# A change to a kernel

A Trainium2 kernel in raw Bass. Each change is traced through the code before it is run; then its result is given, and at the end why.

## The inputs

From the reference program:

~~~python
kernel_name = 'mk_xattn_ffn_d1_seqx_r4_fa3e8d'
~~~

The reference program's inputs, by name, type and shape:

~~~text
x: float32 [8, 256, 512]
fside_S2_0: float32 [256]
ctx_2048: float32 [8, 256, 512]
L0_xattn_k: float32 [32, 512]
L0_ffn_gate_w: float32 [8, 512]
L0_ffn_shared_wg: float32 [704, 512]
L0_ffn_shared_wu: float32 [704, 512]
L0_ffn_shared_wd: float32 [512, 704]
L0_ffn_exp_wg: float32 [8, 352, 512]
L0_ffn_exp_wu: float32 [8, 352, 512]
L0_ffn_exp_wd: float32 [8, 512, 352]
~~~

## The kernel

This version passes the check below. Parts that the changes do not touch are left out, as marked.

~~~python
from contextlib import ExitStack
import concourse.bass as bass
from concourse import mybir
ALU = mybir.AluOpType
ACT = mybir.ActivationFunctionType
AX_X = mybir.AxisListType.X
F32 = mybir.dt.float32
F16 = mybir.dt.float16
I32 = mybir.dt.int32
U32 = mybir.dt.uint32
P = 128
B, S, L = 8, 256, 512
NH = 8
H = S // NH
LB = L // P
HG = 8
G = H // HG
RG = HG * NH
TG = B * RG
Q = TG // P
T = B * S
COLS = B * NH * NH
E = 8
FF = 352
FK = -(-FF // P)
SFF = 704
SM = -(-SFF // P)
SFP = SM * P
SH_GU = LB * 2 * SFP
SH_W = SH_GU + SM * L
SH_PIECE = 1024
SH_PIECES = SH_W // SH_PIECE
EX_W = 2 * LB * FF + FK * L
EX_PARTS = 4
EX_PIECE = EX_W // EX_PARTS
TILES = 2 * T // P + E - 1
EROWS = T + P
TROWS = E * EROWS + P
RING = 4
EPS = 1e-5
ROUTE_SCALE = 2.5
WS = 256.0
SLOTS = -(-TILES // RING) * RING
CONST_W = 4 * P + 20 + SLOTS + Q + 1
KREV = L + P
def xattn_moe(nc, x, ctx, ctx_hidden, skip, krev, gate_w, shared_w, expert_w, consts, table0, zeros, out):
    scaled = nc.dram_tensor("scaled_filters", [H, KREV], F32).ap()
# ... lines 48 to 51 left out
    pair_rows = nc.dram_tensor("pair_rows", [TROWS, L], F32).ap()
    table = nc.dram_tensor("pair_table", [TROWS, 2], I32).ap()
    with ExitStack() as stack:
        def sb(name, shape, dt):
            return stack.enter_context(nc.sbuf_tensor(name, shape, dt))
        def sem(name):
            return stack.enter_context(nc.semaphore(name))
        ps = stack.enter_context(nc.psum_tensor("banks", [P, 8, 512], F32))
        arena = sb("arena", [P, E * EX_W], F32)
        place = [0]
        def carve(words):
            place[0] += words
            return arena[:, place[0] - words:place[0]]
        kv = [carve(LB * COLS) for _ in range(2)]
        kvh = [carve(LB * COLS // 2).bitcast(F16) for _ in range(2)]
        kvl = [carve(LB * COLS // 2).bitcast(F16) for _ in range(2)]
        prod = carve(LB * COLS)
        vT = [carve(LB * TG) for _ in range(2)]
        cT = [carve(LB * TG) for _ in range(2)]
        filt_raw = [carve(L) for _ in range(2)]
        fh = [carve(L // 2).bitcast(F16) for _ in range(2)]
        fl = [carve(L // 2).bitcast(F16) for _ in range(2)]
        ctx_tok = carve(Q * L).rearrange("p (q l) -> p q l", q=Q)
        x_tok2 = carve(Q * L).rearrange("p (q l) -> p q l", q=Q)
        filt_all = prod[0:H, 0:KREV]
        place[0] = E * EX_W - SH_W
        shared_gu = carve(SH_GU)
        shared_d = carve(SH_W - SH_GU)
        early_experts = (E * EX_W - SH_W) // EX_W
        gu_h, gu_l = shared_gu[:, 0:SH_GU // 2].bitcast(F16), shared_gu[:, SH_GU // 2:SH_GU].bitcast(F16)
        d_n = SH_W - SH_GU
        d_h, d_l = shared_d[:, 0:d_n // 2].bitcast(F16), shared_d[:, d_n // 2:d_n].bitcast(F16)
        experts = arena[:, :].bitcast(F16)
        x_tok = [sb(f"x_tok{i}", [P, Q, L], F32) for i in range(2)] + [x_tok2]
        normed = sb("normed", [P, Q, L], F32)
        mixT = sb("mixT", [P, LB * TG], F32)
        xfh = sb("xfh", [P, LB, TG], F16)
        xfl = sb("xfl", [P, LB, TG], F16)
        silu = sb("silu", [P, 512], F32)
        hm = sb("hm", [P, 512], F32)
        skipped = hm
        hTh = sb("hTh", [P, SM, TG], F16)
        hTl = sb("hTl", [P, SM, TG], F16)
        stages = sb("stages", [P, 2 * EX_PIECE], F32)
        stage = [stages[:, 0:EX_PIECE], stages[:, EX_PIECE:2 * EX_PIECE],
                 x_tok[1].rearrange("p q l -> p (q l)")[:, 0:EX_PIECE], mixT[:, 0:EX_PIECE]]
        kept = [stages[:, 0:Q * L].rearrange("p (q l) -> p q l", q=Q)] * 2 + [ctx_tok, normed]
        con = sb("con", [P, CONST_W], F32)
        ident, block8, before, ones = (con[:, i * P:(i + 1) * P] for i in range(4))
# ... lines 101 to 108 left out
        gate_raw = sb("gate_raw", [P, LB * E], F32)
        gate_h = sb("gate_h", [P, LB * E], F16)
# ... lines 111 to 151 left out
        small_in = sem("small_in")
# ... lines 153 to 155 left out
        filt_all_in = sem("filt_all_in")
        filt_scaled = sem("filt_scaled")
# ... lines 158 to 199 left out
        silu_ready = sem("silu_ready")
        hm_done = sem("hm_done")
        hh_ready = sem("hh_ready")
        hl_ready = sem("hl_ready")
# ... lines 204 to 206 left out
        shared_l = sem("shared_l")
        piece_l = sem("piece_l")
        gate_split_h = sem("gate_split_h")
# ... lines 210 to 225 left out
        GATE, UP = bank[4], bank[5]
# ... lines 227 to 242 left out
        for g in range(G):
            turn_order += [("out", g - 1), ("xf", g - 1), ("rank", g - 1)] if g > 0 else []
            turn_order += [("prep", g + 1)] if g < G - 1 else []
        turn_order += [("out", G - 1), ("xf", G - 1), ("rank", G - 1)]
        turn_read = [t for name, g in turn_order for t in turns_of(name, g)]
        def turn_bank(name, g, k):
            n = sum(len(list(turns_of(*w))) for w in turn_order[:turn_order.index((name, g))])
            return bank[6 + (n + k) % 2]
        def backwards(v):
            return bass.AP(v.tensor, v.offset + L - 1, [v.ap[0], [-1, L]])
        def heads(v):
            return v.rearrange("p (a r) -> p a r", r=RG)
        def pieces_after(m):
            return {1: [(3, 0), (3, 1)], 2: [(3, 2), (3, 3)], 3: [(4, 0), (4, 1)], SM - 1: [(4, 2), (4, 3)]}.get(m, [])
        block = stack.enter_context(nc.Block())
        @block.sync
        def _(sp):
            def load_filter(s, par):
                sp.dma_start(filt_raw[par], filters[bass.ds(s, 1), :, :].rearrange("o p l -> (o p) l")
                             ).then_inc(filt_in[par], 16)
            def next_filter(s, par):
                sp.wait_ge(fl_ready, s - 1)
                load_filter(s, par)
            def load_rows(dst, src, done):
                for b2 in range(2):
                    sp.dma_start(dst[b2 * RG:(b2 + 1) * RG, :, :],
                                 src.rearrange("(q t) r l -> t r q l", t=2)[b2]).then_inc(done, 16)
            def load_context(g):
                sp.wait_ge(skip_done, Q * g)
                load_rows(ctx_tok, ctx_rows[g], ctx_in[g])
            def load_hidden(g):
                sp.dma_start(cT[g % 2], ctx_hidden[g]).then_inc(cT_in[g], 16)
            def store(dst, src, done):
                for b2 in range(2):
                    sp.dma_start(dst.rearrange("(q t) r l -> t r q l", t=2)[b2],
                                 src[b2 * RG:(b2 + 1) * RG, :, :]).then_inc(done, 16)
            def load_shared(i, par):
                sp.dma_start(stage[par][:, 0:SH_PIECE], shared_w[:, bass.ds(i * SH_PIECE, SH_PIECE)]
                             ).then_inc(stage_in[par], 16)
            def next_shared(i, par):
                sp.wait_ge(shared_l, i - 1)
                load_shared(i, par)
            def load_piece(e, c):
                sp.dma_start(stage[c], expert_w[bass.ds(e, 1), :, c * EX_PIECE:(c + 1) * EX_PIECE]
                             .rearrange("e p n -> (e p) n")).then_inc(stage_in[c], 16)
            def load_expert(e):
                for c in range(EX_PARTS):
                    sp.wait_ge(piece_l, (e - 1) * EX_PARTS + c + 1)
                    load_piece(e, c)
            load_rows(x_tok[0], x_rows[0], x_in[0])
            sp.dma_start(con[:], consts).then_inc(const_in, 16)
            sp.dma_start(filt_all, krev).then_inc(filt_all_in, 16)
            load_hidden(0)
            sp.dma_start(skip_col[:], skip).then_inc(small_in, 16)
            sp.dma_start(gate_raw[:], gate_w).then_inc(small_in, 16)
            load_rows(ctx_tok, ctx_rows[0], ctx_in[0])
            sp.wait_ge(filt_scaled, 1)
            sp.dma_start(scaled, filt_all).then_inc(filt_stored, 16)
            sp.wait_ge(filt_stored, 16)
            load_filter(0, 0)
# ... lines 303 to 310 left out
            for g in range(G):
# ... lines 312 to 324 left out
                if g > 0:
                    if g == 1:
                        sp.wait_ge(shared_l, SH_PIECES)
                    elif g == 2:
                        sp.wait_ge(rows_sent, 16 * 2 * Q)
# ... lines 330 to 358 left out
            def load_tile(t, slot):
                r = sp.value_load(tile_row[0:1, bass.ds(t, 1)], min_val=0, max_val=TROWS - P)
                sp.dma_start(xg[slot], pair_rows[bass.ds(r, P), :]).then_inc(rows_in[slot], 16)
                sp.dma_start(ids[slot][:], table[bass.ds(r, P), :]).then_inc(ids_in[slot], 16)
            sp.wait_ge(tiles_ready, 1)
            sp.wait_ge(pads_sent, 16 * E)
# ... lines 365 to 382 left out
        def _(pool):
            def outer(s, h, g, par):
                v = heads(vT[g % 2])[:, :, bass.ds(h * NH, NH)]
                c = heads(cT[g % 2])[:, :, bass.ds(h * NH, NH)]
                shape = [P, LB * B, NH, NH]
                nc.gpsimd.tensor_tensor(kv[par].rearrange("p (a i j) -> p a i j", i=NH, j=NH),
                                        v[:, :, :, None].to_broadcast(shape), c[:, :, None, :].to_broadcast(shape),
                                        ALU.mult).then_inc(kv_ready, 1)
            def inverse_root(n):
                pool.wait_ge(var_ready, n + 1)
                nc.gpsimd.tensor_tensor(rstd[:], var_eps[:], minus_half, ALU.pow).then_inc(rstd_ready, 1)
            def send_pairs(g):
                pool.wait_ge(pair_ready, g + 1)
                if g < G - 1:
                    pool.wait_ge(rows_kept, 16 * (g + 1))
                for q in range(Q):
                    for k in range(2):
                        place = bass.IndirectOffsetOnAxis(ap=row[:, q, k:k + 1], axis=0)
                        nc.gpsimd.indirect_dma_start(out=pair_rows, out_offset=place, in_=kept[g][:, q, :],
                                                     in_offset=None).then_inc(rows_sent, 16)
                if g == G - 1:
                    for e in range(E):
                        place = bass.IndirectOffsetOnAxis(ap=pad_row[:, e:e + 1], axis=0)
                        nc.gpsimd.indirect_dma_start(out=pair_rows, out_offset=place, in_=normed[:, 0, :],
                                                     in_offset=None).then_inc(pads_sent, 16)
                for q in range(Q):
                    for k in range(2):
                        place = bass.IndirectOffsetOnAxis(ap=row[:, q, k:k + 1], axis=0)
                        nc.gpsimd.indirect_dma_start(out=table, out_offset=place, in_=pair[:, q, k, :],
                                                     in_offset=None).then_inc(pairs_stored, 16)
            def filter_low(s, par):
                pool.wait_ge(fh_ready, s + 1)
                nc.gpsimd.tensor_tensor(fl[par], backwards(filt_raw[par]), fh[par], ALU.subtract).then_inc(fl_ready, 1)
            def piece(i, par):
                at = i * SH_PIECE
                down_pieces = d_n // SH_PIECE
                if isinstance(i, int) and i < down_pieces:
                    low, high = (w[:, at:at + SH_PIECE] for w in (d_l, d_h))
                else:
                    low, high = (w[:, bass.ds((i - down_pieces) * SH_PIECE, SH_PIECE)] for w in (gu_l, gu_h))
                pool.wait_ge(piece_h, i + 1)
                nc.gpsimd.tensor_tensor(low, stage[par][:, 0:SH_PIECE], high, ALU.subtract).then_inc(shared_l, 1)
            pool.wait_ge(const_in, 16)
            inverse_root(0)
            pool.wait_ge(tokT_done, Q)
            pool.wait_ge(cT_in[0], 16)
            outer(0, 0, 0, 0)
            filter_low(0, 0)
            outer(1, 1, 0, 1)
            filter_low(1, 1)
            piece(0, 0)
            for g in range(G):
                s0 = g * HG
                pool.wait_ge(kvl_ready, s0 + 1)
                outer(s0 + 2, 2, g, 0)
                inverse_root(2 * g if g > 0 else 1)
                filter_low(s0 + 2, 0)
                if g == 0:
                    piece(1, 1)
                pool.wait_ge(kvl_ready, s0 + 2)
                outer(s0 + 3, 3, g, 1)
# ... lines 444 to 470 left out
            def add_tile(t, slot):
                pool.wait_ge(r_y, t + 1)
                if not isinstance(t, int) or t > 0:
                    pool.wait_ge(added, 16 * t)
                pool.sem_inc(pool_passed, 1)
                pool.wait_ge(base_stored, 32 * G)
                nc.gpsimd.indirect_dma_start(
                    out=out, out_offset=bass.IndirectOffsetOnAxis(ap=ids[slot][:, 0:1], axis=0),
                    in_=yg[slot], in_offset=None, compute_op=ALU.add).then_inc(added, 16)
# ... lines 480 to 486 left out
        def _(pe):
            turn = [0]
            def take():
                k = turn[0]
                turn[0] += 1
                if k >= 2:
                    pe.wait_ge(*turn_read[k - 2])
                return bank[6 + k % 2]
            def split_products(dst, w, x, n):
                for k in range(n):
                    (wh, wl), (xh, xl) = w(k), x(k)
                    nc.tensor.matmul(dst, wh, xh, start=(k == 0), stop=False)
                    nc.tensor.matmul(dst, wh, xl, start=False, stop=False)
                    last = nc.tensor.matmul(dst, wl, xh, start=False, stop=(k == n - 1))
                return last
            def convolve(s, par, first=False):
                pe.wait_ge(kvl_ready, s + 1)
                pe.wait_ge(fl_ready, s + 1)
                for n in range(LB):
                    if not first:
                        pe.wait_ge(prod_done, LB * s - LB + 1 + n)
                    last = split_products(
                        bank[n],
                        lambda m: (fh[par][:, (n - m) * P:(n - m + 1) * P], fl[par][:, (n - m) * P:(n - m + 1) * P]),
                        lambda m: (kvh[par][:, m * COLS:(m + 1) * COLS], kvl[par][:, m * COLS:(m + 1) * COLS]), n + 1)
                    last.then_inc(conv_ready, 1)
            def transpose_tile(dst, src, done):
                for lb in range(LB):
                    last = nc.tensor.transpose(dst[:, lb * P:(lb + 1) * P], src(lb), ident)
                last.then_inc(done, 1)
            def prepare(g):
                for q in range(Q):
                    t = take()
                    pe.wait_ge(v_ready, Q * g + q + 1)
                    transpose_tile(t, lambda lb: normed[:, q, lb * P:(lb + 1) * P], tokT_ready)
            def skip_sum(g, q):
                t = take()
                pe.wait_ge(skip_ready, Q * g + q + 1)
                nc.tensor.matmul(t, block8, skipped[:], start=True, stop=True).then_inc(skipsum_ready, 1)
            def mix_out(g):
                pe.wait_ge(mix_done, HG * (g + 1))
                for q in range(Q):
                    transpose_tile(take(), lambda lb: mixT[:, lb * TG + q * P:lb * TG + (q + 1) * P], outT_ready)
            def normed_out(g, q):
                t = take()
                pe.wait_ge(xf_ready, Q * g + q + 1)
                transpose_tile(t, lambda lb: normed[:, q, lb * P:(lb + 1) * P], xfT_ready)
            def logits(g):
                t = take()
                pe.wait_ge(xfl_ready, Q * (g + 1))
                pe.wait_ge(gate_split_l, 1)
                for q in range(Q):
                    last = split_products(
                        t[:, q * E:(q + 1) * E],
                        lambda lb: (xfh[:, lb, q * P:(q + 1) * P], xfl[:, lb, q * P:(q + 1) * P]),
                        lambda lb: (gate_h[:, lb * E:(lb + 1) * E], gate_l[:, lb * E:(lb + 1) * E]), LB)
                last.then_inc(logit_ready, 1)
            def ranks(g):
                t = take()
                pe.wait_ge(picked_ready, g + 1)
                for q in range(Q + 1):
                    for k in range(q):
                        last = nc.tensor.matmul(t[:, q * E:(q + 1) * E], ones, picked[:, k, :],
                                                start=(k == 0), stop=(k == Q - 1))
                    if q < Q:
                        nc.tensor.matmul(t[:, q * E:(q + 1) * E], before, picked[:, q, :], start=(q == 0), stop=True)
                last.then_inc(rank_ready, 1)
            def gate_up(g, m, banks=(GATE, UP), ahead=0):
                pe.wait_ge(hm_done, SM * g + m + 1 - ahead)
                if g > 0:
                    pe.wait_ge(base_ready, Q * g)
                for half, dst in enumerate(banks):
                    last = split_products(
                        dst,
                        lambda lb: (gu_h[:, bass.ds((2 * lb + half) * SFP + m * P, P)],
                                    gu_l[:, bass.ds((2 * lb + half) * SFP + m * P, P)]),
                        lambda lb: (xfh[:, lb, :], xfl[:, lb, :]), LB)
                last.then_inc(gu_ready, 1)
            def down(g, q):
                if q == 0:
                    pe.wait_ge(hl_ready, SM * (g + 1))
                if q >= 2:
                    pe.wait_ge(base_ready, Q * g + q - 1)
                last = split_products(
                    bank[4 + q % 2],
                    lambda k: (hTh[:, k, q * P:(q + 1) * P], hTl[:, k, q * P:(q + 1) * P]),
                    lambda k: (d_h[:, k * L:(k + 1) * L], d_l[:, k * L:(k + 1) * L]), SM)
                last.then_inc(down_ready, 1)
            pe.wait_ge(const_in, 16)
            prepare(0)
            skip_sum(0, 0)
            skip_sum(0, 1)
            for g in range(G):
                s0 = g * HG
                convolve(s0, 0, first=(g == 0))
                if g == 1:
                    for q in range(Q):
                        skip_sum(1, q)
                if g > 0:
                    mix_out(g - 1)
                convolve(s0 + 1, 1)
                if g == 1:
                    pe.wait_ge(shared_l, SH_PIECES)
                if g > 0:
                    normed_out(g - 1, 0)
# ... lines 592 to 626 left out
            def weights_of(t):
                return pe.value_load(tile_w[0:1, bass.ds(t, 1)], min_val=0, max_val=(E - 1) * 2 * EX_W)
            def need_of(t):
                return pe.value_load(tile_need[0:1, t:t + 1], min_val=EX_PARTS, max_val=E * EX_PARTS)
# ... lines 631 to 638 left out
            def tile_in(t, slot, n):
                pe.wait_ge(rows_in[slot], 16 * n)
                transpose_tile(bank[2], lambda lb: xg[slot][:, lb * P:(lb + 1) * P], r_xT)
# ... lines 642 to 648 left out
            def tile_gate_up(t, par, w):
                pe.wait_ge(r_xl, t + 1)
                for half in range(2):
                    last = split_products(
                        bank[half][:, 0:FF],
                        lambda lb: (xgh[par][:, lb * P:(lb + 1) * P], xgl[par][:, lb * P:(lb + 1) * P]),
                        lambda lb: (experts[:, bass.ds(w + (half * LB + lb) * FF, FF)],
                                    experts[:, bass.ds(w + EX_W + (half * LB + lb) * FF, FF)]), LB)
                last.then_inc(r_gu, 1)
            def tile_hidden(t):
                pe.wait_ge(r_hm, t + 1)
                for k in range(FK):
                    c = min(k * P, FF - P)
                    last = nc.tensor.transpose(bank[3][:, k * P:(k + 1) * P], hm[:, c:c + P], ident)
                last.then_inc(r_hT, 1)
            def tile_down(t, w):
                pe.wait_ge(r_hl, t + 1)
                if not isinstance(t, int) or t > 0:
                    pe.wait_ge(r_y, t)
                last = split_products(
                    bank[4],
                    lambda k: (hgh[:, k * P:(k + 1) * P], hgl[:, k * P:(k + 1) * P]),
                    lambda k: (experts[:, bass.ds(w + 2 * LB * FF + k * L, L)],
                               experts[:, bass.ds(w + EX_W + 2 * LB * FF + k * L, L)]), FK)
                last.then_inc(r_down, 1)
            pe.wait_ge(piece_l, first_need)
            tile_gate_up(0, 0, first_weights)
# ... lines 676 to 702 left out
        def _(act):
            def high_parts(s, par, n, reuse=True):
                act.wait_ge(filt_in[par], 16 * n)
                if reuse:
                    act.wait_ge(conv_ready, LB * s - LB)
                nc.scalar.activation(fh[par], backwards(filt_raw[par]), ACT.Copy).then_inc(fh_ready, 1)
                act.wait_ge(kv_ready, s + 1)
                nc.scalar.activation(kvh[par], kv[par], ACT.Copy).then_inc(kvh_ready, 1)
            def turned(g):
                if g >= 2:
                    act.wait_ge(mix_done, HG * (g - 1))
                for q in range(Q):
                    act.wait_ge(tokT_ready, Q * g + q + 1)
                    nc.scalar.copy(vT[g % 2].rearrange("p (a t) -> p a t", a=LB)[:, :, q * P:(q + 1) * P],
                                   turn_bank("prep", g, q).rearrange("p (a t) -> p a t", a=LB)
                                   ).then_inc(tokT_done, 1)
            def normed_high(g):
                act.wait_ge(shift_ready, g + 1)
                for q in range(Q):
                    nc.scalar.activation(normed[:, q, :], x_tok[g % 3][:, q, :], ACT.Identity, bias=shift[:, q:q + 1],
                                         scale=rstd[:, q:q + 1]).then_inc(xf_ready, 1)
                if g > 0:
                    act.wait_ge(gu_ready, SM * g)
                for q in range(Q):
                    act.wait_ge(xfT_ready, Q * g + q + 1)
                    nc.scalar.copy(xfh[:, :, q * P:(q + 1) * P],
                                   turn_bank("xf", g, q).rearrange("p (a t) -> p a t", a=LB)).then_inc(xfh_ready, 1)
            def scores(g):
                act.wait_ge(logit_ready, g + 1)
                nc.scalar.activation(score[:], turn_bank("xf", g, Q)[:, 0:Q * E].rearrange("p (q e) -> p q e", e=E),
                                     ACT.Sigmoid, scale=1 / WS).then_inc(score_ready, 1)
            def gated(g, m, gate=GATE):
                act.wait_ge(gu_ready, SM * g + m + 1)
                nc.scalar.activation(silu[:], gate, ACT.Silu, scale=1 / WS).then_inc(silu_ready, 1)
                act.wait_ge(hm_done, SM * g + m + 2)
                if g > 0:
                    act.wait_ge(down_ready, Q * g)
                nc.scalar.copy(hTh[:, bass.ds(m, 1), :].rearrange("p o t -> p (o t)"), hm[:]).then_inc(hh_ready, 1)
            def piece(dst, par, n, width, scaled_too=False):
                act.wait_ge(stage_in[par], 16 * n)
                raw = stage[par][:, 0:width]
                high = nc.scalar.activation(dst, raw, ACT.Copy, scale=WS)
                if scaled_too:
                    high = nc.scalar.activation(raw, raw, ACT.Copy, scale=WS)
                high.then_inc(piece_h, 1)
            def expert(e, parts=range(EX_PARTS)):
                for c in parts:
                    shared = len(range(c, SH_PIECES, 2)) if c < 2 else 0
                    piece(experts[:, bass.ds(e * (2 * EX_W) + c * EX_PIECE, EX_PIECE)], c, shared + e + 1, EX_PIECE)
            def shared(i, par, n):
                down_pieces = d_n // SH_PIECE
                if isinstance(i, int) and i < down_pieces:
                    piece(d_h[:, i * SH_PIECE:(i + 1) * SH_PIECE], par, n, SH_PIECE, True)
                else:
                    piece(gu_h[:, bass.ds((i - down_pieces) * SH_PIECE, SH_PIECE)], par, n, SH_PIECE, True)
            act.wait_ge(filt_all_in, 16)
            nc.scalar.activation(filt_all, filt_all, ACT.Copy, scale=WS).then_inc(filt_scaled, 1)
            act.wait_ge(small_in, 32)
            nc.scalar.activation(gate_h[:], gate_raw[:], ACT.Copy, scale=WS).then_inc(gate_split_h, 1)
            turned(0)
            high_parts(0, 0, 1, reuse=False)
            for g in range(G):
                s0 = g * HG
                high_parts(s0 + 1, 1, s0 // 2 + 1, reuse=(g > 0))
                if g == 0:
                    shared(0, 0, 1)
                high_parts(s0 + 2, 0, s0 // 2 + 2)
                if g == 0:
                    shared(1, 1, 1)
                else:
                    normed_high(g - 1)
                    scores(g - 1)
# ... lines 775 to 793 left out
                if g == 0:
                    shared(7, 1, 4)
                    shared(8, 0, 5)
            act.wait_ge(mix_done, H)
            expert(0)
            normed_high(G - 1)
            expert(1)
            scores(G - 1)
            gates = (GATE, bank[0])
            expert(2)
            gated(G - 1, 0)
            act.wait_ge(rows_sent, 16 * 2 * Q * (G - 1))
            for m in range(1, SM):
                gated(G - 1, m, gates[m % 2])
                for e, c in pieces_after(m):
                    expert(e, [c])
            def tile_high(t, par):
                act.wait_ge(r_xT, t + 1)
                nc.scalar.copy(xgh[par], bank[2]).then_inc(r_xh, 1)
            act.wait_ge(base_stored, 32 * (G - 1))
            for e in range(early_experts, E):
                if e == E - 2:
                    tile_high(0, 0)
                elif e == E - 1:
                    act.wait_ge(down_ready, Q * G)
                expert(e)
            def tile_silu(t):
                act.wait_ge(r_gu, t + 1)
                nc.scalar.activation(silu[:, 0:FF], bank[0][:, 0:FF], ACT.Silu, scale=1 / WS).then_inc(r_silu, 1)
            def tile_out(t, slot, n):
                act.wait_ge(ids_in[slot], 16 * n)
                act.wait_ge(r_down, t + 1)
                if not isinstance(t, int) or t >= RING:
                    act.wait_ge(added, 16 * (t - RING + 1))
                nc.scalar.activation(yg[slot], bank[4], ACT.Copy, scale=ids[slot][:, 1:2].bitcast(F32)
                                     ).then_inc(r_y, 1)
            def tile_hidden_high(t):
                act.wait_ge(r_hT, t + 1)
                nc.scalar.copy(hgh, bank[3][:, 0:FK * P]).then_inc(r_hh, 1)
            tile_silu(0)
            tile_high(1, 1)
            tile_hidden_high(0)
            for t in range(1, RING + 1):
                tile_silu(t)
                tile_high(t + 1, (t + 1) % 2)
                if t == 1:
                    act.wait_ge(base_stored, 32 * G)
                tile_out(t - 1, (t - 1) % RING, (t - 1) // RING + 1)
                tile_hidden_high(t)
# ... lines 843 to 857 left out
        def _(dve):
            steps = [0]
            def link(*ins):
                for i in ins:
                    i.then_inc(dve_step, 1)
                    steps[0] += 1
                dve.wait_ge(dve_step, steps[0])
            def low_parts(s, par):
                dve.wait_ge(kvh_ready, s + 1)
                nc.vector.tensor_tensor(kvl[par], kv[par], kvh[par], ALU.subtract).then_inc(kvl_ready, 1)
            def finish(s, h, g):
                products(s, h, g)
                total(s, h)
            def products(s, h, g):
                if not isinstance(s, int) or s > 0:
                    dve.wait_ge(mix_done, s)
                for n in range(LB):
                    dve.wait_ge(conv_ready, LB * s + n + 1)
                    c = heads(cT[g % 2])[:, n * B:(n + 1) * B, bass.ds(h * NH, NH)]
                    nc.vector.tensor_tensor(
                        prod[:, n * COLS:(n + 1) * COLS].rearrange("p (b i j) -> p b i j", i=NH, j=NH),
                        bank[n].rearrange("p (b i j) -> p b i j", i=NH, j=NH),
                        c[:, :, :, None].to_broadcast([P, B, NH, NH]), ALU.mult).then_inc(prod_done, 1)
            def total(s, h):
                dve.wait_ge(prod_done, LB * s + LB)
                nc.vector.tensor_reduce(heads(mixT)[:, :, bass.ds(h * NH, NH)],
                                        prod.rearrange("p (a i j) -> p a j i", i=NH, j=NH), AX_X, ALU.add
                                        ).then_inc(mix_done, 1)
            def moments(src):
                link(*[nc.vector.bn_stats(stats[:, q, :], src[:, q, :]) for q in range(Q)])
                link(*[nc.vector.bn_aggr(meanvar[:, q, :], stats[:, q, :]) for q in range(Q)])
                nc.vector.tensor_scalar(var_eps[:], meanvar[:, :, 1], EPS, None, ALU.add).then_inc(var_ready, 1)
            def value_moments(g):
                dve.wait_ge(x_in[g], 32)
                moments(x_tok[g % 3])
            def values(g):
                if g >= 2:
                    dve.wait_ge(rows_kept, 16 * (g - 1))
                    dve.wait_ge(xfT_ready, Q * (g - 1))
                dve.wait_ge(rstd_ready, (0 if g == 0 else 2 * g - 1) + 1)
                for q in range(Q):
                    nc.vector.tensor_scalar(normed[:, q, :], x_tok[g % 3][:, q, :], meanvar[:, q, 0:1], rstd[:, q:q + 1],
                                            ALU.subtract, ALU.mult).then_inc(v_ready, 1)
            def skip_product(g, q):
                if q > 0:
                    dve.wait_ge(skipsum_ready, Q * g + q)
                dve.wait_ge(v_ready, Q * g + q + 1)
                dve.wait_ge(ctx_in[g], 32)
                nc.vector.scalar_tensor_tensor(out=skipped[:], in0=ctx_tok[:, q, :], scalar=skip_col[:, g:g + 1],
                                               in1=normed[:, q, :], op0=ALU.mult, op1=ALU.mult).then_inc(skip_ready, 1)
            def skip_term(g, q):
                dve.wait_ge(skipsum_ready, Q * g + q + 1)
                if q + 1 < Q:
                    skip_product(g, q + 1)
                c, r = ctx_tok[:, q, :], x_tok[g % 3][:, q, :]
                t = nc.vector.tensor_tensor(c, turn_bank("prep", g, 2 * Q + q), c, ALU.mult)
                link(t)
                nc.vector.tensor_tensor(r, r, c, ALU.add).then_inc(skip_done, 1)
            def normed_low(g, tiles=range(Q)):
                for q in tiles:
                    dve.wait_ge(xfh_ready, Q * g + q + 1)
                    c = slice(q * P, (q + 1) * P)
                    nc.vector.tensor_tensor(xfl[:, :, c], turn_bank("xf", g, q).rearrange("p (a t) -> p a t", a=LB),
                                            xfh[:, :, c], ALU.subtract).then_inc(xfl_ready, 1)
            def pick(g):
                dve.wait_ge(score_ready, g + 1)
# ... lines 924 to 958 left out
            def tile_table():
# ... lines 960 to 966 left out
                link(nc.vector.tensor_tensor(past[:], tile_no[:, :, None].to_broadcast(shape),
                                             n_end[:, None, :].to_broadcast(shape), ALU.is_ge))
                link(nc.vector.tensor_tensor(past_n[:], past[:], n_f[:, None, :].to_broadcast(shape), ALU.mult),
                     nc.vector.tensor_reduce(t_exp[:], past[:], AX_X, ALU.add))
                link(nc.vector.tensor_reduce(t_start, past_n[:], AX_X, ALU.add),
                     nc.vector.scalar_tensor_tensor(out=t_row[:], in0=t_exp[:], scalar=float(EROWS // P), in1=tile_no,
                                                    op0=ALU.mult, op1=ALU.add))
                link(nc.vector.tensor_tensor(t_row[:], t_row[:], t_start, ALU.subtract),
                     nc.vector.tensor_scalar(tile_w[:], t_exp[:], float(E - 1), float(2 * EX_W), ALU.min, ALU.mult))
                link(nc.vector.tensor_scalar(t_exp[:], t_exp[:], float(E - 1), None, ALU.min))
                link(nc.vector.tensor_scalar(tile_need[:], t_exp[:], float(EX_PARTS), float(EX_PARTS), ALU.mult, ALU.add))
                nc.vector.tensor_scalar(tile_row[:], t_row[:], float(E * EROWS // P), float(P), ALU.min, ALU.mult
                                        ).then_inc(tiles_ready, 1)
            def gated(g, m, up=UP):
                dve.wait_ge(silu_ready, SM * g + m + 1)
                if not isinstance(m, int) or SM * g + m > 0:
                    dve.wait_ge(hl_ready, SM * g + m)
                nc.vector.scalar_tensor_tensor(out=hm[:], in0=up, scalar=1 / WS, in1=silu[:], op0=ALU.mult,
                                               op1=ALU.mult).then_inc(hm_done, 1)
                dve.wait_ge(hh_ready, SM * g + m + 1)
                one = "p o t -> p (o t)"
                nc.vector.tensor_tensor(hTl[:, bass.ds(m, 1), :].rearrange(one), hm[:],
                                        hTh[:, bass.ds(m, 1), :].rearrange(one), ALU.subtract).then_inc(hl_ready, 1)
            def add_shared(g, q):
                dve.wait_ge(down_ready, Q * g + q + 1)
                r = x_tok[g % 3][:, q, :]
                nc.vector.scalar_tensor_tensor(out=r, in0=bank[4 + q % 2], scalar=1 / WS, in1=r, op0=ALU.mult,
                                               op1=ALU.add).then_inc(base_ready, 1)
            def mixed(g):
                for q in range(Q):
                    dve.wait_ge(outT_ready, Q * g + q + 1)
                    r = x_tok[g % 3][:, q, :]
                    nc.vector.scalar_tensor_tensor(out=r, in0=turn_bank("out", g, q), scalar=1 / WS, in1=r,
                                                   op0=ALU.mult, op1=ALU.add).then_inc(x1_done, 1)
                dve.wait_ge(x1_done, Q * (g + 1))
                moments(x_tok[g % 3])
                if g < G - 1:
                    total(HG * (g + 1), 0)
                dve.wait_ge(rstd_ready, (2 * g + 2 if g < G - 1 else 2 * G - 1) + 1)
                nc.vector.scalar_tensor_tensor(out=shift[:], in0=meanvar[:, :, 0], scalar=-1.0, in1=rstd[:],
                                               op0=ALU.mult, op1=ALU.mult).then_inc(shift_ready, 1)
            def expert_piece(e, c):
                at = e * (2 * EX_W) + c * EX_PIECE
                dve.wait_ge(piece_h, SH_PIECES + e * EX_PARTS + c + 1)
                nc.vector.scalar_tensor_tensor(
                    out=experts[:, bass.ds(at + EX_W, EX_PIECE)], in0=stage[c], scalar=WS,
                    in1=experts[:, bass.ds(at, EX_PIECE)], op0=ALU.mult, op1=ALU.subtract).then_inc(piece_l, 1)
            def expert(e, parts=range(EX_PARTS)):
                for c in parts:
                    expert_piece(e, c)
# ... lines 1017 to 1019 left out
            nc.vector.tensor_copy(next_row[:], first_row).then_inc(hm_done, 1)
            dve.wait_ge(gate_split_h, 1)
            nc.vector.scalar_tensor_tensor(out=gate_l[:], in0=gate_raw[:], scalar=WS, in1=gate_h[:], op0=ALU.mult,
                                           op1=ALU.subtract).then_inc(gate_split_l, 1)
            skip_product(0, 0)
            skip_term(0, 0)
# ... lines 1026 to 1096 left out
            ups = (UP, bank[1])
            gated(G - 1, 0)
            pairs(G - 1)
            for m in range(1, SM):
                gated(G - 1, m, ups[m % 2])
                for e, c in pieces_after(m):
                    expert_piece(e, c)
                if m == 3:
                    tile_table()
            def tile_low(t, par):
                dve.wait_ge(r_xh, t + 1)
                nc.vector.tensor_tensor(xgl[par], bank[2], xgh[par], ALU.subtract).then_inc(r_xl, 1)
            for e in range(early_experts, E):
                if e == E - 2:
                    tile_low(0, 0)
                expert(e)
                if e < E - 1:
                    add_shared(G - 1, 2 * (e - early_experts))
                    add_shared(G - 1, 2 * (e - early_experts) + 1)
            def tile_gated(t):
                dve.wait_ge(r_silu, t + 1)
                nc.vector.scalar_tensor_tensor(out=hm[:, 0:FF], in0=bank[1][:, 0:FF], scalar=1 / WS,
                                               in1=silu[:, 0:FF], op0=ALU.mult, op1=ALU.mult).then_inc(r_hm, 1)
            def tile_hidden_low(t):
                dve.wait_ge(r_hh, t + 1)
                nc.vector.tensor_tensor(hgl, bank[3][:, 0:FK * P], hgh, ALU.subtract).then_inc(r_hl, 1)
            tile_gated(0)
            tile_low(1, 1)
            tile_hidden_low(0)
            with dve.Fori(0, (TILES - 3) // 2) as j:
                for u in range(1, 3):
# ... lines 1128 to 1136 left out
def constants():
    import numpy as np
    con = np.zeros((P, CONST_W), np.float32)
    p = np.arange(P)
    con[:, 0:P] = np.eye(P)
    con[:, P:2 * P] = p[:, None] // NH == p[None, :] // NH
    con[:, 2 * P:3 * P] = p[:, None] < p[None, :]
    con[:, 3 * P:4 * P] = 1
    c = 4 * P
    con[:, c:c + 8] = np.arange(8)
    con[:, c + 8:c + 12] = -0.5
    con[:, c + 12:c + 20] = np.arange(E) * EROWS
    con[:, c + 20:c + 20 + SLOTS] = np.arange(SLOTS)
    con[:, -1] = p
    con[:, c + 20 + SLOTS:-1] = (np.arange(Q)[None] * 2 + p[:, None] // RG) * S + p[:, None] % RG
    table = np.zeros((TROWS, 2), np.int32)
    table[:, 0] = T + np.arange(TROWS) % P
    return con, table, np.zeros((P, L), np.float32)
def kernel(x, fside_S2_0, ctx_2048, L0_xattn_k, L0_ffn_gate_w, L0_ffn_shared_wg, L0_ffn_shared_wu, L0_ffn_shared_wd,
           L0_ffn_exp_wg, L0_ffn_exp_wu, L0_ffn_exp_wd):
    import numpy as np
    import concourse.bacc as bacc
    from concourse.bass_utils import run_bass_kernel_spmd
    def rows(w, n):
        w = w.reshape(*w.shape[:-2], n, P, w.shape[-1])
        w = np.moveaxis(w, -3, -2)
        return w.reshape(*w.shape[:-2], n * w.shape[-1])
    def padded(w, n):
        return np.concatenate([w, np.zeros((*w.shape[:-1], n - w.shape[-1]), w.dtype)], -1)
    a = {k: np.asarray(v) for k, v in dict(
        x=x, skip=fside_S2_0, ctx=ctx_2048, k=L0_xattn_k, gate=L0_ffn_gate_w, sg=L0_ffn_shared_wg, su=L0_ffn_shared_wu,
        sd=L0_ffn_shared_wd, eg=L0_ffn_exp_wg, eu=L0_ffn_exp_wu, ed=L0_ffn_exp_wd).items()}
    con, table, zeros = constants()
    gu = np.concatenate([padded(a["sg"].T, SFP), padded(a["su"].T, SFP)], -1)
    sd = padded(a["sd"], SFP).T
    ed = a["ed"]
    whole = (FK - 1) * P
    last = np.concatenate([np.zeros((E, L, FK * P - FF), ed.dtype), ed[:, :, whole:]], -1)
    ed = np.concatenate([ed[:, :, 0:whole], last], -1)
    t = lambda w: np.swapaxes(w, -1, -2)
    arrays = {
        "x": a["x"], "ctx": a["ctx"],
        "ctx_hidden": a["ctx"].reshape(B, G, RG, LB, P).transpose(1, 4, 3, 0, 2).reshape(G, P, LB * TG),
        "skip": np.tile(a["skip"].reshape(G, RG).T, (2, 1)),
        "krev": padded(a["k"][:, ::-1], KREV),
        "gate_w": rows(a["gate"].T, LB),
        "shared_w": np.concatenate([rows(sd, SM), rows(gu, LB)], -1),
        "expert_w": np.concatenate([rows(t(a["eg"]), LB), rows(t(a["eu"]), LB), rows(t(ed), FK)], -1),
        "consts": con, "table0": table, "zeros": zeros,
    }
    arrays = {f"in_{k}": np.ascontiguousarray(v) for k, v in arrays.items()}
    nc = bacc.Bacc("TRN2", target_bir_lowering=False, num_devices=1)
    args = [nc.dram_tensor(k, v.shape, mybir.dt.from_np(v.dtype), kind="ExternalInput").ap() for k, v in arrays.items()]
    out = nc.dram_tensor("out", (T + P, L), F32, kind="ExternalOutput").ap()
    xattn_moe(nc, *args, out)
    r = run_bass_kernel_spmd(nc, [arrays], core_ids=[0])
    return r.results[0]["out"][0:T].reshape(B, S, L)
~~~

## The check

Each version is built for the chip and then run in the instruction-level simulator with its race detector on. The run must end, and the outputs must be finite and agree with the reference within bounds. A version can fail by a data race, a semaphore race, a deadlock, NaN or inf, wrong values, a read of memory that it has not written, or a refusal by the build. The simulator fills memory that was never written with NaN and refuses most reads of bytes that still belong to an earlier tile. The race detector takes semaphore waits and drains, with what follows from them, as order. Queue order serves between TensorE's matmuls and transposes, except in the row-tile case below; on another engine it does not order a compute instruction's write after an earlier compute instruction's read, whatever the distance. It also counts as data races, when nothing orders them, two engines on one PSUM bank and 32-partition quadrant, reads included; two matmuls from different row tiles of one tiling mode into one bank and quadrant; and two Pool instructions in which different Q7 cores both read or both write the same 16 partitions, the cores being counted from each operand's start partition. A wait on an engine's compute instruction covers its earlier compute instructions. Most reads of SBUF or PSUM bytes last written under another tensor's name are refused, padding included.

## Change 1, to the kernel above

~~~diff
--- before.py
+++ after.py
@@ -25,11 +25,11 @@
 FK = -(-FF // P)
 SFF = 704
 SM = -(-SFF // P)
-SFP = SM * P
-SH_GU = LB * 2 * SFP
+HALF = SFF % P
+SH_GU = LB * 2 * SFF
 SH_W = SH_GU + SM * L
 SH_PIECE = 1024
-SH_PIECES = SH_W // SH_PIECE
+SH_PIECES = -(-SH_W // SH_PIECE)
 EX_W = 2 * LB * FF + FK * L
 EX_PARTS = 4
 EX_PIECE = EX_W // EX_PARTS
@@ -77,7 +77,6 @@
         place[0] = E * EX_W - SH_W
         shared_gu = carve(SH_GU)
         shared_d = carve(SH_W - SH_GU)
-        early_experts = (E * EX_W - SH_W) // EX_W
         gu_h, gu_l = shared_gu[:, 0:SH_GU // 2].bitcast(F16), shared_gu[:, SH_GU // 2:SH_GU].bitcast(F16)
         d_n = SH_W - SH_GU
         d_h, d_l = shared_d[:, 0:d_n // 2].bitcast(F16), shared_d[:, d_n // 2:d_n].bitcast(F16)
@@ -252,6 +251,15 @@
             return bass.AP(v.tensor, v.offset + L - 1, [v.ap[0], [-1, L]])
         def heads(v):
             return v.rearrange("p (a r) -> p a r", r=RG)
+        def shared_width(i):
+            return min(SH_PIECE, SH_W - i * SH_PIECE) if isinstance(i, int) else SH_PIECE
+        def shared_piece(i, down, gate_up):
+            down_pieces = d_n // SH_PIECE
+            if isinstance(i, int) and i < down_pieces:
+                return down[:, i * SH_PIECE:(i + 1) * SH_PIECE]
+            return gate_up[:, bass.ds((i - down_pieces) * SH_PIECE, shared_width(i))]
+        def half_tile(m):
+            return isinstance(m, int) and m == 0
         def pieces_after(m):
             return {1: [(3, 0), (3, 1)], 2: [(3, 2), (3, 3)], 3: [(4, 0), (4, 1)], SM - 1: [(4, 2), (4, 3)]}.get(m, [])
         block = stack.enter_context(nc.Block())
@@ -414,14 +422,10 @@
                 pool.wait_ge(fh_ready, s + 1)
                 nc.gpsimd.tensor_tensor(fl[par], backwards(filt_raw[par]), fh[par], ALU.subtract).then_inc(fl_ready, 1)
             def piece(i, par):
-                at = i * SH_PIECE
-                down_pieces = d_n // SH_PIECE
-                if isinstance(i, int) and i < down_pieces:
-                    low, high = (w[:, at:at + SH_PIECE] for w in (d_l, d_h))
-                else:
-                    low, high = (w[:, bass.ds((i - down_pieces) * SH_PIECE, SH_PIECE)] for w in (gu_l, gu_h))
+                width = shared_width(i)
                 pool.wait_ge(piece_h, i + 1)
-                nc.gpsimd.tensor_tensor(low, stage[par][:, 0:SH_PIECE], high, ALU.subtract).then_inc(shared_l, 1)
+                nc.gpsimd.tensor_tensor(shared_piece(i, d_l, gu_l), stage[par][:, 0:width], shared_piece(i, d_h, gu_h),
+                                        ALU.subtract).then_inc(shared_l, 1)
             pool.wait_ge(const_in, 16)
             inverse_root(0)
             pool.wait_ge(tokT_done, Q)
@@ -555,22 +559,22 @@
                 pe.wait_ge(hm_done, SM * g + m + 1 - ahead)
                 if g > 0:
                     pe.wait_ge(base_ready, Q * g)
-                for half, dst in enumerate(banks):
-                    last = split_products(
-                        dst,
-                        lambda lb: (gu_h[:, bass.ds((2 * lb + half) * SFP + m * P, P)],
-                                    gu_l[:, bass.ds((2 * lb + half) * SFP + m * P, P)]),
-                        lambda lb: (xfh[:, lb, :], xfl[:, lb, :]), LB)
+                for half, dst in enumerate(banks[0:1] if half_tile(m) else banks):
+                    def weights(lb):
+                        c = bass.ds(lb * 2 * SFF + half * (SFF - HALF) + m * P, P)
+                        return gu_h[:, c], gu_l[:, c]
+                    last = split_products(dst, weights, lambda lb: (xfh[:, lb, :], xfl[:, lb, :]), LB)
                 last.then_inc(gu_ready, 1)
             def down(g, q):
                 if q == 0:
                     pe.wait_ge(hl_ready, SM * (g + 1))
                 if q >= 2:
                     pe.wait_ge(base_ready, Q * g + q - 1)
+                rows = [slice(0, HALF if half_tile(k) else P) for k in range(SM)]
                 last = split_products(
                     bank[4 + q % 2],
-                    lambda k: (hTh[:, k, q * P:(q + 1) * P], hTl[:, k, q * P:(q + 1) * P]),
-                    lambda k: (d_h[:, k * L:(k + 1) * L], d_l[:, k * L:(k + 1) * L]), SM)
+                    lambda k: (hTh[rows[k], k, q * P:(q + 1) * P], hTl[rows[k], k, q * P:(q + 1) * P]),
+                    lambda k: (d_h[rows[k], k * L:(k + 1) * L], d_l[rows[k], k * L:(k + 1) * L]), SM)
                 last.then_inc(down_ready, 1)
             pe.wait_ge(const_in, 16)
             prepare(0)
@@ -733,11 +737,12 @@
                                      ACT.Sigmoid, scale=1 / WS).then_inc(score_ready, 1)
             def gated(g, m, gate=GATE):
                 act.wait_ge(gu_ready, SM * g + m + 1)
-                nc.scalar.activation(silu[:], gate, ACT.Silu, scale=1 / WS).then_inc(silu_ready, 1)
+                p = slice(0, HALF if half_tile(m) else P)
+                nc.scalar.activation(silu[p, :], gate[p, :], ACT.Silu, scale=1 / WS).then_inc(silu_ready, 1)
                 act.wait_ge(hm_done, SM * g + m + 2)
                 if g > 0:
                     act.wait_ge(down_ready, Q * g)
-                nc.scalar.copy(hTh[:, bass.ds(m, 1), :].rearrange("p o t -> p (o t)"), hm[:]).then_inc(hh_ready, 1)
+                nc.scalar.copy(hTh[p, bass.ds(m, 1), :].rearrange("p o t -> p (o t)"), hm[p, :]).then_inc(hh_ready, 1)
             def piece(dst, par, n, width, scaled_too=False):
                 act.wait_ge(stage_in[par], 16 * n)
                 raw = stage[par][:, 0:width]
@@ -750,15 +755,7 @@
                     shared = len(range(c, SH_PIECES, 2)) if c < 2 else 0
                     piece(experts[:, bass.ds(e * (2 * EX_W) + c * EX_PIECE, EX_PIECE)], c, shared + e + 1, EX_PIECE)
             def shared(i, par, n):
-                down_pieces = d_n // SH_PIECE
-                if isinstance(i, int) and i < down_pieces:
-                    piece(d_h[:, i * SH_PIECE:(i + 1) * SH_PIECE], par, n, SH_PIECE, True)
-                else:
-                    piece(gu_h[:, bass.ds((i - down_pieces) * SH_PIECE, SH_PIECE)], par, n, SH_PIECE, True)
-            act.wait_ge(filt_all_in, 16)
-            nc.scalar.activation(filt_all, filt_all, ACT.Copy, scale=WS).then_inc(filt_scaled, 1)
-            act.wait_ge(small_in, 32)
-            nc.scalar.activation(gate_h[:], gate_raw[:], ACT.Copy, scale=WS).then_inc(gate_split_h, 1)
+                piece(shared_piece(i, d_h, gu_h), par, n, shared_width(i), True)
             turned(0)
             high_parts(0, 0, 1, reuse=False)
             for g in range(G):
@@ -811,7 +808,7 @@
                 act.wait_ge(r_xT, t + 1)
                 nc.scalar.copy(xgh[par], bank[2]).then_inc(r_xh, 1)
             act.wait_ge(base_stored, 32 * (G - 1))
-            for e in range(early_experts, E):
+            for e in range(E - 3, E):
                 if e == E - 2:
                     tile_high(0, 0)
                 elif e == E - 1:
@@ -981,12 +978,15 @@
                 dve.wait_ge(silu_ready, SM * g + m + 1)
                 if not isinstance(m, int) or SM * g + m > 0:
                     dve.wait_ge(hl_ready, SM * g + m)
-                nc.vector.scalar_tensor_tensor(out=hm[:], in0=up, scalar=1 / WS, in1=silu[:], op0=ALU.mult,
+                p = slice(0, HALF if half_tile(m) else P)
+                if half_tile(m):
+                    up = GATE[HALF:2 * HALF, :]
+                nc.vector.scalar_tensor_tensor(out=hm[p, :], in0=up, scalar=1 / WS, in1=silu[p, :], op0=ALU.mult,
                                                op1=ALU.mult).then_inc(hm_done, 1)
                 dve.wait_ge(hh_ready, SM * g + m + 1)
                 one = "p o t -> p (o t)"
-                nc.vector.tensor_tensor(hTl[:, bass.ds(m, 1), :].rearrange(one), hm[:],
-                                        hTh[:, bass.ds(m, 1), :].rearrange(one), ALU.subtract).then_inc(hl_ready, 1)
+                nc.vector.tensor_tensor(hTl[p, bass.ds(m, 1), :].rearrange(one), hm[p, :],
+                                        hTh[p, bass.ds(m, 1), :].rearrange(one), ALU.subtract).then_inc(hl_ready, 1)
             def add_shared(g, q):
                 dve.wait_ge(down_ready, Q * g + q + 1)
                 r = x_tok[g % 3][:, q, :]
@@ -1106,13 +1106,13 @@
             def tile_low(t, par):
                 dve.wait_ge(r_xh, t + 1)
                 nc.vector.tensor_tensor(xgl[par], bank[2], xgh[par], ALU.subtract).then_inc(r_xl, 1)
-            for e in range(early_experts, E):
+            for e in range(E - 3, E):
                 if e == E - 2:
                     tile_low(0, 0)
                 expert(e)
                 if e < E - 1:
-                    add_shared(G - 1, 2 * (e - early_experts))
-                    add_shared(G - 1, 2 * (e - early_experts) + 1)
+                    add_shared(G - 1, 2 * (e - E + 3))
+                    add_shared(G - 1, 2 * (e - E + 3) + 1)
             def tile_gated(t):
                 dve.wait_ge(r_silu, t + 1)
                 nc.vector.scalar_tensor_tensor(out=hm[:, 0:FF], in0=bank[1][:, 0:FF], scalar=1 / WS,
@@ -1167,8 +1167,9 @@
         x=x, skip=fside_S2_0, ctx=ctx_2048, k=L0_xattn_k, gate=L0_ffn_gate_w, sg=L0_ffn_shared_wg, su=L0_ffn_shared_wu,
         sd=L0_ffn_shared_wd, eg=L0_ffn_exp_wg, eu=L0_ffn_exp_wu, ed=L0_ffn_exp_wd).items()}
     con, table, zeros = constants()
-    gu = np.concatenate([padded(a["sg"].T, SFP), padded(a["su"].T, SFP)], -1)
-    sd = padded(a["sd"], SFP).T
+    gate, up, whole = a["sg"].T, a["su"].T, SFF - HALF
+    gu = np.concatenate([gate[:, whole:], up[:, whole:], gate[:, 0:whole], up[:, 0:whole]], -1)
+    sd = np.concatenate([padded(a["sd"][:, whole:], P), a["sd"][:, 0:whole]], -1).T
     ed = a["ed"]
     whole = (FK - 1) * P
     last = np.concatenate([np.zeros((E, L, FK * P - FF), ed.dtype), ed[:, :, whole:]], -1)
@@ -1180,7 +1181,7 @@
         "skip": np.tile(a["skip"].reshape(G, RG).T, (2, 1)),
         "krev": padded(a["k"][:, ::-1], KREV),
         "gate_w": rows(a["gate"].T, LB),
-        "shared_w": np.concatenate([rows(sd, SM), rows(gu, LB)], -1),
+        "shared_w": padded(np.concatenate([rows(sd, SM), rows(gu, LB)], -1), SH_PIECES * SH_PIECE),
         "expert_w": np.concatenate([rows(t(a["eg"]), LB), rows(t(a["eu"]), LB), rows(t(ed), FK)], -1),
         "consts": con, "table0": table, "zeros": zeros,
     }
~~~

### Trace

1. The hunks, in order.
 - Constants: `SFP` goes, `HALF = SFF % P` arrives, `SH_GU` uses `SFF`, and `SH_PIECES` rounds up.
 - `early_experts` goes.
 - New helpers `shared_width`, `shared_piece` and `half_tile`.
 - Pool `piece` uses the helpers (`d_l`, `gu_l`, `stage`, `piece_h`, `shared_l`).
 - PE `gate_up` gets one bank for m=0 and new column offsets; `down` takes 64 rows for k=0.
 - ACT `gated` works on partition slices of `silu`, `hTh` and `hm`.
 - ACT `shared` shrinks to one line. Four statements after it also go: `act.wait_ge(filt_all_in, 16)`, the scaling of `filt_all`, `act.wait_ge(small_in, 32)`, and the write of `gate_h`.
 - The ACT late loop becomes `range(E - 3, E)`.
 - DVE `gated` slices `hm` and `hTl` and reads `GATE[HALF:2 * HALF, :]` for m=0.
 - The DVE late loop uses `E - 3`.
 - Host: packing of `gu`, `sd` and padded `shared_w`.

2. Sizes. SFF=704, HALF=64, SM=6. SH_GU = 4·2·704 = 5632, SH_W = 5632 + 6·512 = 8704, and SH_PIECES = 9 (8.5 rounded up). Earlier the sum was 6144 + 3072 = 9216, also 9 pieces, so waits on `SH_PIECES` keep their value. EX_W = 2816 + 1536 = 4352 and the arena is 34816 words. The shared region starts at 26112, exactly at expert 6 (6·4352). The printed carves end at 24576 words (8192 for kv, kvh and kvl, 2048 for prod, 8192 for vT and cT, 2048 for filters, 4096 for the two token tiles), below 26112. The old `early_experts` was 25600 // 4352 = 5, and E−3 = 5. The loop is unchanged, and `2 * (e - E + 3)` gives q = 0 and 2 for e = 5 and 6.

3. Does the short last piece stay in bounds? d_n = 3072 makes 3 down pieces. Piece 0 is columns 0:1024 of `d_h`; piece 4 is 1024:2048 of `gu_h`; piece 8 starts at 5120 with width min(1024, 8704−8192) = 512 and ends at 5632, the width of `gu_h`. The SP load takes 1024 columns at 8192, up to 9216, which `padded(..., SH_PIECES * SH_PIECE)` supplies. `shared(8, 0, 5)` passes an int, so the ACT side is exact. The Pool call for piece 8 is in lines left out.

4. Do the `gate_up` columns match the packing? Host order per 1408-column block is gate tail 64, up tail 64, gate 640, up 640. m=0, half 0: offset lb·1408, columns 0:128, which is gate tail then up tail. m=1: half 0 gives 128:256, the first gate block; half 1 gives 640+128 = 768, the first up block. m=5: 640:768 and 1280:1408, the last. `sd` has the tail in its first 128 rows with zero padding, then the whole blocks, so k=0 of `down` pairs with m=0. The values agree.

5. Does `down` with 64 rows mix row tiles in one bank? All operands start at partition 0, so every matmul starts at row 0 and PE order serves for the accumulation. Who writes `hTh[0:64, 0]` and `hTl[0:64, 0]`? ACT's copy under `hh_ready` and DVE's subtract under `hl_ready`; PE waits for `hl_ready` SM·(g+1). Rows 64:128 are not read for k=0. Closed.

6. DVE for m=0 reads PSUM partitions 64:128 with `silu[0:64]` from SBUF and writes `hm[0:64]`. There is one PSUM tensor input and one SBUF tensor input, so the two-SBUF-input quadrant hazard in the Trainium skill's VectorE page does not arise. ACT reads quadrants 0 and 1 of GATE, and DVE waits for `silu_ready` before reading quadrants 2 and 3. The next tile in `gate_up` waits for `hm_done`. No conflict appears in the printed lines.

7. Now the removed ACT statements. Which waits go with them? The first removed computation ended with `.then_inc(filt_scaled, 1)`, and the second with `.then_inc(gate_split_h, 1)`. The diff's added lines contain neither name. The passing code has these as the single scaling of `filt_all` and the single high split of `gate_raw`; the new ACT block goes straight from `piece(shared_piece(i, d_h, gu_h), ...)` to `turned(0)`.

8. Who waits on `filt_scaled`? SP: `sp.wait_ge(filt_scaled, 1)` stands after `load_rows(ctx_tok, ctx_rows[0], ctx_in[0])`, and is unchanged. By hand: SP issues x rows, constants, `krev` into `filt_all`, hidden, skip, gate and context loads; then it waits for 1 while the value is 0. The store `sp.dma_start(scaled, filt_all)` and `load_filter(0, 0)` lie behind this wait, so `filt_in[0]` never rises from SP. SP's remaining queue, the shared and expert loads included, is also behind it.

9. What do the others do? ACT: `turned(0)` needs `tokT_ready`, which follows from x rows, `rstd` and the PE transposes, so it runs. Then `high_parts(0, 0, 1, reuse=False)` starts with `act.wait_ge(filt_in[par], 16 * n)`, that is 16, and the value stays 0. ACT stops; `fh_ready`, `kvh_ready` and `piece_h` are never raised. Pool runs `outer(0, 0, 0, 0)`, then `filter_low(0, 0)` waits for `fh_ready` 1 and stops. PE issues `prepare(0)` and can go no further than `convolve(0, 0)`, which needs `kvl_ready` 1.

10. DVE independently: `dve.wait_ge(gate_split_h, 1)` follows the `next_row` copy, and its only printed increment was the removed ACT line. DVE stops there, before `gate_l` and `skip_product(0, 0)`. PE's `skip_sum(0, 0)` then waits for `skip_ready` and stops even before the convolution. Thus two separate waits each freeze the program.

11. Could a left-out line raise either semaphore? Those lines are the same in both versions, and the passing order depends on the removed instructions: an earlier increment of `filt_scaled` would let SP store `filt_all` before ACT scaled it, and a second producer of `gate_split_h` not ordered after ACT's write would let DVE read `gate_h` early. Nothing printed supplies one.

12. Could an earlier fault appear instead? `gate_h` is now unwritten, but its first reader is behind `gate_split_h`. Unscaled `filt_all` is not stored, because SP stops first. The loads before the stop keep their destinations and order, and the early vector, Pool and PE work is unchanged. The new operands in steps 3 to 6 show no illegal form.

13. Weighing: the tail packing and bank sharing are consistent where printed. The missing increments of `filt_scaled` and `gate_split_h` are met at the very start and on every schedule, ahead of anything the half tile might do. The forecast is that SP, ACT, Pool, PE and DVE all come to rest on waits that no instruction can meet, and the run does not end.

Verdict before the run: it deadlocks (chance of passing: 2 in 100).

### Result

The version deadlocked.

~~~text
DeadlockException: Deadlock detected!
simulate(): machine quiescent with 27 timeline(s) still parked — deadlock:
  core 0 I-1311: parked on SemWait { wait: SyncWait { sync_type: semaphore, id: 147, ant_name: Some("skip_ready"), wait_mode: sem_ge_imm, wait_value: Some(1), wait_reg: None }, receive_overhead_ns: 29 }
  core 0 I-62: parked on SemWait { wait: SyncWait { sync_type: semaphore, id: 115, ant_name: Some("filt_scaled"), wait_mode: sem_ge_imm, wait_value: Some(1), wait_reg: None }, receive_overhead_ns: 0 }
  core 0 I-637: parked on SemWait { wait: SyncWait { sync_type: semaphore, id: 139, ant_name: Some("fh_ready"), wait_mode: sem_ge_imm, wait_value: Some(1), wait_reg: None }, receive_overhead_ns: 35 }
[cut]
~~~

## Trying a fix

Steps 7 to 10 found this. I-62 is SP's wait for `filt_scaled` 1, I-637 Pool's for `fh_ready` 1, I-1311 PE's for `skip_ready` 1. The message is cut before any `gate_split_h` line. The four removed ACT statements must return before `turned(0)`.

~~~diff
--- before.py
+++ after.py
@@ -757,4 +757,8 @@
             def shared(i, par, n):
                 piece(shared_piece(i, d_h, gu_h), par, n, shared_width(i), True)
+            act.wait_ge(filt_all_in, 16)
+            nc.scalar.activation(filt_all, filt_all, ACT.Copy, scale=WS).then_inc(filt_scaled, 1)
+            act.wait_ge(small_in, 32)
+            nc.scalar.activation(gate_h[:], gate_raw[:], ACT.Copy, scale=WS).then_inc(gate_split_h, 1)
             turned(0)
             high_parts(0, 0, 1, reuse=False)
~~~

Both semaphores regain their increments, after the loads they depend on, so SP and DVE pass their first waits and the others follow. No count or space changes. The half tile now runs for the first time: the read of `GATE[HALF:2 * HALF, :]` beside `silu[0:64]`, the 64-row matmuls in `down` and the 512-column last piece. Their offsets and waits agree where printed; left-out calls of `piece` and `gated` are the remaining risk. Chance of passing: 86 in 100.

The patched version passed the check.

The run confirms that the four lines end the deadlock and that the half tile passes with them (the patched version was not run on a chip). This is a cure that gives up nothing the change set out to do. No other printed place needs mending. "must return before `turned(0)`" is too strong: the filter scaling has to precede the `filt_in` wait in `high_parts(0, 0, 1, reuse=False)`, and a place between the two calls would likely also do.

## Why change 1 failed

A wait whose only increment is gone cannot be met; this comes from the code. Before the change each increment rode on the activation that wrote the data, behind `act.wait_ge(filt_all_in, 16)` or `act.wait_ge(small_in, 32)`. A chip would hang as well (not run); the Trainium skill's page on debugging hangs lists unsatisfiable semaphore waits as a cause.

The trace in hindsight. Steps 7, 8 and 10 decided it and hold. The message bears out step 10's order: PE parks on `skip_ready`, ahead of the convolution that step 9 named as a bound.

The recounts hold: 8704 words and 9 pieces, the shared region at 26112, carves up to 24576, and 5632 columns.

Step 3 left the Pool call for piece 8 to unseen lines, and step 11 inferred that no other producer stands there. The deadlock supports step 11. The patched version passed with that Pool call untouched, and with the half-tile packing and slices of steps 4 to 6.

To carry over. When an edit removes statements, list every semaphore that they increment and check that the increments that remain can still meet each wait that stays.
